# A change to a kernel

A Trainium2 kernel in Tile for eight cores. Each change is traced through the code before it is run; then its result is given, and at the end why.

## The inputs

From the reference program:

~~~python
kernel_name = 'mk_metaformer_d1_conv_nchw256_r2_8085ef'
_drawn_inputs = setup_float32
def setup_float32(seed: int=0):
    np.random.seed(seed)
    _w = jnp.asarray
    def _rec_inputs():
        import jax
        import jax.numpy as jnp
        _gk = jax.random.key(0)
        x = -0.0005153 + 1.001 * jax.random.normal(jax.random.fold_in(_gk, 1), (4, 128, 56, 56), jnp.float32)
        return x
    x = _rec_inputs()
    def _L0_conv_setup():
        import jax, jax.numpy as jnp
        import numpy as np
        B, C, G, K, S, P, R = (4, 128, 16, 7, 1, 3, 4)
        H = W = 56
        key = jax.random.key(0)
        k1, k2, k3 = jax.random.split(key, 3)
        x = jax.random.normal(k1, (B, C, H, W), jnp.float32)
        reduce_w = jax.random.normal(k2, (C // R, C), jnp.float32) * 0.05
        reduce_b = jnp.zeros((C // R,), jnp.float32)
        span_w = jax.random.normal(k3, (K * K * G, C // R), jnp.float32) * 0.05
        span_b = jnp.zeros((K * K * G,), jnp.float32)
        return {'x': x, 'reduce_w': reduce_w, 'reduce_b': reduce_b, 'span_w': span_w, 'span_b': span_b}
    _L0_conv_all = _L0_conv_setup()
    _L0_conv_in = {k: v for k, v in _L0_conv_all.items() if k in ('reduce_w', 'reduce_b', 'span_w', 'span_b')}
    del _L0_conv_all
    def _L0_ffn_setup():
        import jax, jax.numpy as jnp
        import numpy as np
        N_EXPERTS = 8
        TOP_K = 2
        key = jax.random.key(0)
        ks = jax.random.split(key, 5)
        B, T, C, E, H = (8, 1024, 128, 8, 341)
        scale = 1.0 / np.sqrt(C)
        return {'x': jax.random.normal(ks[0], (B, T, C), dtype=jnp.float32), 'router_w': jax.random.normal(ks[1], (E, C), dtype=jnp.float32) * scale, 'w1': jax.random.normal(ks[2], (E, H, C), dtype=jnp.float32) * scale, 'w2': jax.random.normal(ks[3], (E, C, H), dtype=jnp.float32) * (1.0 / np.sqrt(H)), 'w3': jax.random.normal(ks[4], (E, H, C), dtype=jnp.float32) * scale}
    _L0_ffn_all = _L0_ffn_setup()
    _L0_ffn_in = {k: v for k, v in _L0_ffn_all.items() if k in ('router_w', 'w1', 'w2', 'w3')}
    del _L0_ffn_all
    return {'x': x, 'L0_conv_reduce_w': _L0_conv_in['reduce_w'], 'L0_conv_reduce_b': _L0_conv_in['reduce_b'], 'L0_conv_span_w': _L0_conv_in['span_w'], 'L0_conv_span_b': _L0_conv_in['span_b'], 'L0_ffn_router_w': _L0_ffn_in['router_w'], 'L0_ffn_w1': _L0_ffn_in['w1'], 'L0_ffn_w2': _L0_ffn_in['w2'], 'L0_ffn_w3': _L0_ffn_in['w3']}
def setup_float32(seed=0):
    import zlib
    import numpy as np
    out = dict(_drawn_inputs(seed))
    spreads = {'L0_conv_reduce_b': (0.0, 0.1), 'L0_conv_span_b': (0.0, 0.1)}
    factors = {}
    for name, (base, spread) in spreads.items():
        noise = np.random.default_rng([zlib.crc32(name.encode()), seed]).standard_normal(out[name].shape)
        drawn = base * np.exp(spread * noise) if base else spread * noise
        out[name] = jnp.asarray(drawn.astype(out[name].dtype))
    for name, factor in factors.items():
        out[name] = (out[name] * factor).astype(out[name].dtype)
    return out
def setup_inputs():
    return {k: jnp.asarray(v).astype(jnp.bfloat16) for k, v in setup_float32(0).items()}
~~~

## The kernel

This version passes the check below.

~~~python
from contextlib import ExitStack
import concourse.bass as bass
from concourse import mybir
from concourse.kernels.custom_comms.operand import get_peer_info
from concourse.libnrt import ArmIdentity
DT = mybir.dt
AF = mybir.ActivationFunctionType
ALU = mybir.AluOpType
AX = mybir.AxisListType
BF, F32, F16 = DT.bfloat16, DT.float32, DT.float16
C, W, NE, HH = 128, 56, 8, 341
HC = 114
TOK = 784
CAP = 288
NS = NE * CAP
GC = 768
YP = 786
GA = 5
NA, NB = GA * CAP, (NE - GA) * CAP
MAGIC = 12582912.0
NT, TP = 7, 112
def input_shard_spec():
    return {"x": (("core_a", "core_b"), None, None, None)}
def kernel(tc, ins, outs):
    nc = tc.nc
    x = ins["x"]
    rw, rb = ins["L0_conv_reduce_w"], ins["L0_conv_reduce_b"]
    sw, sbias = ins["L0_conv_span_w"], ins["L0_conv_span_b"]
    wr, w1, w2, w3 = (ins["L0_ffn_" + n] for n in ("router_w", "w1", "w2", "w3"))
    out = outs[0]
    load = {"A": 0.0, "D": 0.0}
    EN = mybir.EngineType
    def evac(o, i, cols, eng=None):
        ca, cd = cols / 1.2 + 60, cols / 0.96 + 70
        if eng is None:
            eng = "A" if load["A"] + ca <= load["D"] + cd else "D"
        load[eng] += ca if eng == "A" else cd
        if eng == "A":
            nc.scalar.activation(o, i, AF.Copy)
        else:
            nc.vector.tensor_copy(o, i)
    def merge(a, b, na=1, nb=1):
        live = [a, b]
        while live[0] is not None or live[1] is not None:
            for i, n in ((0, na), (1, nb)):
                for _ in range(n):
                    if live[i] is not None and next(live[i], "end") == "end":
                        live[i] = None
    def limit(g, n):
        for _ in range(n):
            yield next(g)
    def chain(*gens):
        for g in gens:
            yield from g
    def merge_gen(a, b):
        live = [a, b]
        while live:
            for g in list(live):
                if next(g, "end") == "end":
                    live.remove(g)
            yield
    def run(g):
        for _ in g:
            pass
    with ExitStack() as es:
        cst = es.enter_context(tc.tile_pool(name="cst", bufs=1))
        wk = es.enter_context(tc.tile_pool(name="wk", bufs=2))
        psp = es.enter_context(tc.tile_pool(name="psp", bufs=8, space=bass.MemoryType.PSUM))
        def pst(shape, dtype=F32, name="ps"):
            return psp.tile(shape, dtype, name=name, tag="ps")
        order = lambda: tc.manual_schedule(engines={EN.PE, EN.Activation, EN.DVE, EN.Pool, EN.SP})
        xb = cst.tile([128, 34, W], BF, name="xb")
        idn = cst.tile([128, 128], BF, name="idn")
        eps6 = cst.tile([128, 1], F32, name="eps6")
        cen = cst.tile([128, 128], BF, name="cen")
        onesm = cst.tile([128, 128], BF, name="onesm")
        rwn = cst.tile([32, 128], BF, name="rwn")
        spn = cst.tile([98, 8, 97], BF, name="spn")
        sbn = cst.tile([8, 98], BF, name="sbn")
        hrow = cst.tile([1, 33], BF, name="hrow")
        rwT = cst.tile([128, 97], BF, name="rwT")
        wrn = cst.tile([8, 128], BF, name="wrn")
        w1n = cst.tile([HC, NE, 3, 128], BF, name="w1n", tag="s0")
        w3n = cst.tile([HC, NE, 3, 128], BF, name="w3n", tag="s1")
        w2n = cst.tile([128, NE, HH], BF, name="w2n", tag="s2")
        xn = cst.tile([128, 34, W], BF, name="xn")
        xw = cst.tile([128, 6, 34, 16], BF, name="xw", tag="s4")
        spd = cst.tile([97, 8, 160], BF, name="spd")
        def startup():
            nc.scalar.preload_act_table_set("natural_log_exp_and_others")
            pid = nc.sync.partition_id()
            hb = pid & 1
            nc.vector.memset(xb[:, 0:3, :], 0.0)
            nc.vector.memset(xb[:, 31:34, :], 0.0)
            nc.sync.dma_start(out=xb[:, bass.ds(3 - hb * 3, 31), :], in_=x[0, :, bass.ds(hb * 25, 31), :])
            nc.gpsimd.memset(idn[:], 0.0)
            nc.gpsimd.affine_select(out=idn[:], in_=idn[:], pattern=[[-1, 128]], compare_op=ALU.not_equal, fill=1.0, base=0, channel_multiplier=1)
            nc.vector.memset(eps6[:], 1e-6)
            nc.vector.tensor_scalar(cen[:], idn[:], -1.0 / 128, None, op0=ALU.add)
            nc.vector.memset(onesm[:], 1.0 / 128)
            swv = sw[:, :].rearrange("(k p) r -> p k r", p=98)
            nc.scalar.dma_start(out=spn[:, :, 0:32], in_=swv)
            nc.scalar.dma_start(out=spn[:, :, 64:96], in_=swv)
            nc.scalar.dma_start(out=rwn[:], in_=rw[:, :])
            nc.scalar.dma_start(out=sbn[:], in_=sbias[:].rearrange("(k n) -> k n", k=8))
            nc.scalar.dma_start(out=hrow[:, 0:32], in_=rb[:].rearrange("(o n) -> o n", o=1))
            nc.scalar.dma_start(out=wrn[:], in_=wr[:, :])
            nc.vector.memset(spn[:, :, 32:64], 0.0)
            nc.vector.memset(hrow[:, 32:33], 1.0)
            nc.vector.memset(rwT[:], 0.0)
            for k in range(3):
                n = min(HC, HH - k * HC)
                nc.sync.dma_start(out=w1n[0:n, :, k, :], in_=w1[:, k * HC:k * HC + n, :].rearrange("e h c -> h e c"))
                nc.sync.dma_start(out=w3n[0:n, :, k, :], in_=w3[:, k * HC:k * HC + n, :].rearrange("e h c -> h e c"))
            nc.sync.dma_start(out=w2n[:], in_=w2[:, :, :].rearrange("e c h -> c e h"))
            nc.vector.memset(xw[:, 0, :, 0:3], 0.0)
            nc.vector.memset(xw[:, 5, :, 9:16], 0.0)
            nc.vector.memset(spd[:], 0.0)
        mhalf = cst.tile([TP, NT], F32, name="mhalf")
        nc.vector.memset(mhalf[:], -0.5)
        e4 = cst.tile([128, 4, 128], BF, name="e4")
        ce4 = cst.tile([128, 4, 128], BF, name="ce4")
        rs = cst.tile([128, 4], F32, name="rs")
        wrT = cst.tile([128, 8], BF, name="wrT")
        hbias = cst.tile([97, 1], F32, name="hbias")
        def table():
            nc.scalar.preload_act_table_set("silu_and_others")
            load["A"] += 1300
            yield
        def masks():
            pt = pst([128, 8], BF)
            nc.tensor.transpose(pt[:], wrn[:], idn[0:8, 0:8])
            nc.vector.tensor_copy(wrT[:], pt[:])
            nc.vector.memset(e4[:], 0.0)
            yield
            for g in range(4):
                v = lambda t: t.rearrange("p (j g e) -> p g j e", g=4, e=8)[:, g]
                nc.vector.tensor_copy(v(e4[:, g, :]), v(idn[:]))
            yield
            nc.vector.tensor_reduce(rs[:], e4[:], axis=AX.X, op=ALU.add)
            nc.vector.tensor_scalar(rs[:], rs[:], 1.0 / 128, None, op0=ALU.mult)
            yield
            for g in range(4):
                nc.vector.tensor_scalar(ce4[:, g, :], e4[:, g, :], rs[:, g:g + 1], None, op0=ALU.subtract)
            yield
            load["D"] += 2500
        K = {}
        def band(shape, dtype, pattern, fills, name, fill0=0.0):
            t = cst.tile(shape, dtype, name=name)
            nc.gpsimd.memset(t[:], fill0)
            for base, cm, op, fill in fills:
                nc.gpsimd.affine_select(out=t[:], in_=t[:], pattern=pattern, compare_op=op, fill=fill, base=base, channel_multiplier=cm)
            K[name] = t
        def routing_consts():
            for t in every:
                nc.gpsimd.memset(t[:], 0.0)
                yield
            band([TP, TP], BF, [[1, TP]], [(0, -1, ALU.is_gt, 0.0)], "ltri", 1.0)
            K["ones1"] = cst.tile([TP, TP], BF, name="ones1")
            nc.gpsimd.memset(K["ones1"][:], 1.0)
            yield
            K["eoff"] = cst.tile([1, NT, NE], BF, name="eoff")
            for e in range(NE):
                nc.gpsimd.memset(K["eoff"][:, :, e:e + 1], float(e * CAP - 1024))
            K["tie"] = cst.tile([TP, NE], F32, name="tie")
            for e in range(NE):
                nc.gpsimd.memset(K["tie"][:, e:e + 1], 1.0 + e * 2.0 ** -20)
            yield
            io = cst.tile([TP, 144, 2 * NT], DT.int32, name="io", tag="s3")
            nc.gpsimd.iota(io[:], pattern=[[1, 144], [0, 2 * NT]], base=0, channel_multiplier=0)
            yield
            K["ia"] = cst.tile([TP, 144, 2 * NT], F16, name="ia")
            nc.gpsimd.tensor_copy(K["ia"][:], io[:])
            yield
            K["ib"] = cst.tile([TP, 16, 2 * NT], F16, name="ib")
            nc.gpsimd.tensor_scalar(K["ib"][:], K["ia"][:, 0:16, :], -1024.0, None, op0=ALU.add)
            tki = cst.tile([TP, 2, NT], DT.int32, name="tki")
            nc.gpsimd.iota(tki[:], pattern=[[0, 2], [TP, NT]], base=0, channel_multiplier=1)
            K["tk"] = cst.tile([TP, 2 * NT], F16, name="tk")
            nc.gpsimd.tensor_copy(K["tk"][:], tki[:].rearrange("p a b -> p (a b)"))
            yield
            band([16, 8, 16], F16, [[0, 8], [-1, 16]], [(0, 1, ALU.not_equal, 1.0)], "rep")
            yield
            band([TP, 8, 16], F16, [[0, 8], [-1, 16]], [(-16 * k, 1, ALU.not_equal, 1.0) for k in range(7)], "b16")
            yield
            band([TP, NT], F32, [[-16, NT]], [(0, 1, ALU.is_ge, 0.0)], "m7", 1.0)
            nc.gpsimd.affine_select(out=K["m7"][:], in_=K["m7"][:], pattern=[[16, NT]], compare_op=ALU.is_ge, fill=0.0, base=15, channel_multiplier=-1)
            yield
        def conv_weights():
            yield
            pt = pst([128, 32], BF)
            nc.tensor.transpose(pt[:], rwn[:], idn[0:32, 0:32])
            for c in (0, 64):
                nc.vector.tensor_copy(rwT[:, c:c + 32], pt[:])
            nc.vector.memset(hbias[:], 0.0)
            ph = pst([97, 1])
            for c in (0, 64):
                nc.tensor.matmul(ph[c:c + 33], lhsT=hrow[:], rhs=idn[0:1, 0:1], start=True, stop=True)
                nc.vector.tensor_copy(hbias[c:c + 33], ph[c:c + 33])
            yield
            pt = pst([98, 8], BF)
            nc.tensor.transpose(pt[:], sbn[:], idn[0:8, 0:8])
            for c in (32, 96):
                nc.vector.tensor_copy(spn[:, :, c], pt[:])
            yield
            pt = pst([97, 8, 98], BF)
            for k in range(8):
                nc.tensor.transpose(pt[:, k, :], spn[:, k, :], idn[0:98, 0:98])
            for b, o in ((0, 0), (64, 49)):
                dst = lambda p0, p1: spd[p0:p1, :, 32:144].rearrange("p k (y q) -> p k y q", q=16)[:, :, :, 0:7]
                for kk in range(8):
                    nc.vector.tensor_copy(dst(b, b + 33)[:, kk], pt[b:b + 33, kk, o:o + 49].rearrange("p (y q) -> p y q", q=7))
                    if kk % 4 == 3:
                        yield
        def ln(r0, r1):
            n = (r1 - r0) * W
            xc = pst([128, 7 * W])
            nc.tensor.matmul(xc[:, 0:n], lhsT=cen[:], rhs=xb[:, r0:r1, :].rearrange("p a b -> p (a b)"), start=True, stop=True)
            sq = wk.tile([128, 7 * W], BF, name="sq")
            nc.scalar.activation(sq[:, 0:n], xc[:, 0:n], AF.Square)
            yield
            va = pst([128, 7 * W])
            nc.tensor.matmul(va[:, 0:n], lhsT=onesm[:], rhs=sq[:, 0:n], start=True, stop=True)
            lg = wk.tile([128, 7 * W], F32, name="ln")
            nc.scalar.activation(lg[:, 0:n], va[:, 0:n], AF.Ln, bias=eps6[:, 0:1])
            nc.scalar.activation(lg[:, 0:n], lg[:, 0:n], AF.Exp, scale=-0.5)
            yield
            xnf = xn[:, r0:r1, :].rearrange("p a b -> p (a b)")
            nc.vector.tensor_tensor(xnf, in0=xc[:, 0:n], in1=lg[:, 0:n], op=ALU.mult)
            nc.gpsimd.tensor_copy(xw[:, 0, r0:r1, 3:16], xn[:, r0:r1, 0:13])
            for tx in range(1, 5):
                (nc.vector if tx < 3 else nc.gpsimd).tensor_copy(xw[:, tx, r0:r1, :], xn[:, r0:r1, 10 * tx - 3:10 * tx + 13])
            nc.gpsimd.tensor_copy(xw[:, 5, r0:r1, 0:9], xn[:, r0:r1, 47:56])
            load["A"] += 1500
            load["D"] += 1000
            yield
        w1T = cst.tile([128, NE, 3, HC], BF, name="w1T")
        w3T = cst.tile([128, NE, 3, HC], BF, name="w3T")
        w2T = cst.tile([HC, NE, 3, 128], BF, name="w2T")
        def weight_prep():
            for e in range(NE):
                for wn, wT in ((w1n, w1T), (w3n, w3T)):
                    pt = pst([128, 3, HC], BF)
                    for k in range(3):
                        n = min(HC, HH - k * HC)
                        nc.tensor.transpose(pt[:, k, 0:n], wn[0:n, e, k, :], idn[0:n, 0:n])
                    evac(wT[:, e].rearrange("p a b -> p (a b)")[:, 0:HH], pt[:].rearrange("p a b -> p (a b)")[:, 0:HH], HH)
                    yield
                pt = pst([HC, 3, 128], BF)
                for k in range(3):
                    n = min(HC, HH - k * HC)
                    nc.tensor.transpose(pt[0:n, k, :], w2n[:, e, k * HC:k * HC + n], idn[:])
                evac(w2T[0:HC, e, 0:2, :], pt[0:HC, 0:2, :], 256)
                evac(w2T[0:HC - 1, e, 2, :], pt[0:HC - 1, 2, :], 128)
                yield
        def conv(hf, res):
            r0 = 14 * hf
            h = wk.tile([97, 14, 60], BF, name="h")
            nc.gpsimd.memset(h[:, :, 56:60], 0.0)
            for k in range(2):
                ph = pst([97, 7 * W])
                nc.tensor.matmul(ph[:], lhsT=rwT[:], rhs=xn[:, r0 + 3 + 7 * k:r0 + 10 + 7 * k, :].rearrange("p a b -> p (a b)"), start=True, stop=True)
                nc.scalar.activation(h[:, 7 * k:7 * k + 7, 0:W], ph[:].rearrange("p (a b) -> p a b", b=W), AF.Identity, bias=hbias[:, 0:1])
                load["A"] += 400
                yield
            xt = wk.tile([128, 42, 128], BF, name="xt", bufs=1)
            B4 = [wk.tile([128, 4, 20, 42], BF, name="B", bufs=4) for _ in range(4)]
            def windows(i):
                t0, t1 = 8 * i, min(42, 8 * i + 8)
                pt = pst([128, 8, 128], BF)
                for t in range(t0, t1):
                    tx, ty = t // 7, t % 7
                    nc.tensor.transpose(pt[:, t - t0, :], xw[:, tx, r0 + 2 * ty:r0 + 2 * ty + 8, :].rearrange("p a b -> p (a b)"), idn[:])
                evac(xt[:, t0:t1, :], pt[:, 0:t1 - t0, :], (t1 - t0) * 128)
            for gp in range(8):
                for dy in range(2):
                    pb = [pst([128, 10, 42]) for _ in range(2)]
                    for dx in range(10):
                        for o in range(2):
                            p = 64 * o
                            st = 16 + (1 - dy) * 16 - dx
                            rhs = h[p:p + 33, dy:14:2, dx:60:10].rearrange("p y t -> p t y")
                            nc.tensor.matmul(pb[o][:, dx, :], lhsT=spd[p:p + 33, gp, st:st + 128], rhs=rhs, start=True, stop=True)
                    for o in range(2):
                        evac(B4[gp // 2][:, 2 * (gp % 2) + o, 10 * dy:10 * dy + 10, :], pb[o][:], 420)
                    yield
                if 1 <= gp < 7:
                    windows(gp - 1)
                    yield
            ur = wk.tile([128, 7, 8, W], BF, name="ur", bufs=1)
            for ty in range(7):
                pu = pst([128, 8, 60])
                for tx in range(6):
                    t = tx * 7 + ty
                    nd = 10 if tx < 5 else 6
                    for j in range(4):
                        rhs = B4[j][:, :, :, t].rearrange("p g (y d) -> p (g y) d", y=2)[:, :, 0:nd]
                        nc.tensor.matmul(pu[32 * j:32 * j + 32, :, 10 * tx:10 * tx + nd], lhsT=xt[:, t, 32 * j:32 * j + 32], rhs=rhs, start=True, stop=True, tile_position=(0, 32 * j))
                evac(ur[:, ty], pu[:, :, 0:W], 448)
                yield
            for msk, ident in ((ce4, cen), (e4, idn)):
                parts = []
                for y0, y1 in ((0, 4), (4, 7)):
                    n = (y1 - y0) * 112
                    p = pst([128, 448])
                    for g in range(4):
                        nc.tensor.matmul(p[:, 0:n], lhsT=msk[:, g, :], rhs=ur[:, y0:y1, 2 * g:2 * g + 2, :].rearrange("p a b w -> p a (b w)"), start=(g == 0), stop=False)
                    nc.tensor.matmul(p[:, 0:n], lhsT=ident[:], rhs=xb[:, r0 + 3 + 2 * y0:r0 + 3 + 2 * y1, :].rearrange("p a b -> p (a b)"), start=False, stop=True)
                    parts.append((y0 * 112, n, p))
                    yield
                res.append(parts)
        def small(n=130):
            load["D"] += n
        def front(hf, res, F):
            TC, T = res
            ones1 = K["ones1"]
            bc = lambda t: t.unsqueeze(2).to_broadcast([TP, NT, NE])
            flat = lambda t: t.rearrange("p a b -> p (a b)")
            flat2 = lambda t: t.rearrange("p j a b -> p j (a b)")
            two = lambda t: flat(t).unsqueeze(1).to_broadcast([TP, 2, NT * NE])
            t_bf = F["t_bf"] = wk.tile([128, TOK], BF, name="t_bf")
            sq = wk.tile([128, TOK], BF, name="sq2")
            hi = wk.tile([128, TOK], BF, name="hi")
            lo = wk.tile([128, TOK], BF, name="lo")
            for (o, n, p) in TC:
                nc.scalar.activation(sq[:, o:o + n], p[:, 0:n], AF.Square)
                nc.vector.tensor_copy(hi[:, o:o + n], p[:, 0:n])
                load["A"] += n / 1.2 + 60
                yield
                nc.vector.tensor_tensor(lo[:, o:o + n], in0=p[:, 0:n], in1=hi[:, o:o + n], op=ALU.subtract)
                load["D"] += 2 * n / 0.96 + 130
            pv = pst([TP, NT])
            for k in range(NT):
                s = slice(k * TP, k * TP + TP)
                nc.tensor.matmul(pv[:, k:k + 1], lhsT=sq[:, s], rhs=onesm[:, 0:1], start=True, stop=True)
            ve = wk.tile([TP, NT], F32, name="ve")
            nc.vector.tensor_scalar(ve[:], pv[:], 1e-5, None, op0=ALU.add)
            rstd = wk.tile([TP, NT], F32, name="rstd")
            nc.gpsimd.tensor_tensor(rstd[:], in0=ve[:], in1=mhalf[:], op=ALU.pow)
            rstb = wk.tile([TP, NT], BF, name="rstb")
            nc.gpsimd.tensor_copy(rstb[:], rstd[:])
            yield
            pl = pst([TP, NT, NE])
            for k in range(NT):
                s = slice(k * TP, k * TP + TP)
                nc.tensor.matmul(pl[:, k, :], lhsT=hi[:, s], rhs=wrT[:], start=True, stop=False)
                nc.tensor.matmul(pl[:, k, :], lhsT=lo[:, s], rhs=wrT[:], start=False, stop=True)
            for (o, n, p) in T:
                evac(t_bf[:, o:o + n], p[:, 0:n], n, "A")
            yield
            m1 = wk.tile([TP, NT], F32, name="m1")
            nc.vector.tensor_reduce(m1[:], pl[:], axis=AX.X, op=ALU.max)
            small()
            yield
            d = wk.tile([TP, NT, NE], F32, name="d")
            nc.vector.tensor_tensor(d[:], in0=pl[:], in1=bc(m1[:]), op=ALU.subtract)
            small()
            yield
            yield
            nc.vector.tensor_tensor(d[:], in0=d[:], in1=bc(rstd[:]), op=ALU.mult)
            small()
            yield
            dp = wk.tile([TP, NT, NE], F32, name="dp")
            nc.vector.scalar_tensor_tensor(dp[:], in0=d[:], scalar=1.0, in1=K["tie"][:].unsqueeze(1).to_broadcast([TP, NT, NE]), op0=ALU.subtract, op1=ALU.mult)
            th = wk.tile([TP, NT, NE], F32, name="th")
            nc.scalar.activation(th[:], d[:], AF.Tanh, scale=0.5)
            small()
            yield
            nc.vector.tensor_reduce(m1[:], dp[:], axis=AX.X, op=ALU.max)
            pb = [pst([128, 4, TP]) for _ in range(2)]
            for k in range(NT):
                nc.tensor.matmul(pb[k // 4][:, k % 4, :], lhsT=rstb[:, k:k + 1].to_broadcast([TP, 128]), rhs=idn[0:TP, 0:TP], start=True, stop=True)
            small()
            yield
            k12 = wk.tile([TP, 2, NT, NE], F32, name="k12")
            nc.vector.tensor_tensor(k12[:, 0], in0=dp[:], in1=bc(m1[:]), op=ALU.is_equal)
            den = wk.tile([TP, NT, NE], F32, name="den")
            nc.vector.tensor_scalar(den[:], th[:], -1.0, 1.0, op0=ALU.mult, op1=ALU.add)
            small(230)
            yield
            d2 = wk.tile([TP, NT, NE], F32, name="d2")
            nc.vector.scalar_tensor_tensor(d2[:], in0=k12[:, 0], scalar=-1e30, in1=dp[:], op0=ALU.mult, op1=ALU.add)
            nc.vector.reciprocal(den[:], den[:])
            small(550)
            yield
            m2 = wk.tile([TP, NT], F32, name="m2")
            nc.vector.tensor_reduce(m2[:], d2[:], axis=AX.X, op=ALU.max)
            ex = wk.tile([TP, NT, NE], F32, name="ex")
            nc.vector.scalar_tensor_tensor(ex[:], in0=th[:], scalar=1.0, in1=den[:], op0=ALU.add, op1=ALU.mult)
            small(260)
            yield
            sel = wk.tile([TP, NT, NE], BF, name="sel")
            nc.vector.tensor_tensor(sel[:], in0=dp[:], in1=bc(m2[:]), op=ALU.is_ge)
            tn = F["tn"] = wk.tile([128, TOK], BF, name="tn")
            nc.vector.tensor_tensor(tn[:, 0:448], in0=hi[:, 0:448], in1=flat(pb[0][:]), op=ALU.mult)
            small(660)
            yield
            pp = pst([TP, NT, NE])
            ppf, self_ = flat(pp[:]), flat(sel[:])
            nc.tensor.matmul(ppf, lhsT=K["ltri"][:], rhs=self_, start=True, stop=False)
            nc.tensor.matmul(ppf, lhsT=ones1[0:1, :], rhs=flat(K["eoff"][:]), start=False, stop=False)
            for k in range(1, NT):
                nc.tensor.matmul(ppf[:, k * NE:], lhsT=ones1[:], rhs=self_[:, 0:(NT - k) * NE], start=False, stop=(k == NT - 1))
            pc = pst([TP, NE])
            for k in range(NT):
                nc.tensor.matmul(pc[:], lhsT=ones1[:], rhs=sel[:, k, :], start=(k == 0), stop=(k == NT - 1))
            nc.vector.tensor_tensor(k12[:, 1], in0=sel[:], in1=k12[:, 0], op=ALU.subtract)
            nc.vector.tensor_tensor(tn[:, 448:784], in0=hi[:, 448:784], in1=flat(pb[1][:, 0:3, :]), op=ALU.mult)
            small(550)
            yield
            sp_ = wk.tile([TP, 2, NT, NE], F32, name="sp_")
            nc.vector.tensor_tensor(flat2(sp_[:]), in0=ppf.unsqueeze(1).to_broadcast([TP, 2, NT * NE]), in1=flat2(k12[:]), op=ALU.mult)
            z = wk.tile([TP, NT], F32, name="z")
            nc.vector.tensor_reduce(z[:], ex[:], axis=AX.X, op=ALU.add)
            small(310)
            yield
            s12 = wk.tile([TP, 2 * NT], F32, name="s12")
            nc.vector.tensor_reduce(s12[:], sp_[:].rearrange("p j a b -> p (j a) b"), axis=AX.X, op=ALU.add)
            ge = wk.tile([TP, 2, NT, NE], F32, name="ge")
            nc.vector.tensor_tensor(flat2(ge[:]), in0=two(ex[:]), in1=flat2(k12[:]), op=ALU.mult)
            small(370)
            yield
            sa = wk.tile([TP, 2 * NT], F32, name="sa")
            nc.vector.tensor_scalar(sa[:], s12[:], -7.5, 1.0 / 16, op0=ALU.add, op1=ALU.mult)
            g12 = wk.tile([TP, 2, NT], F32, name="g12")
            nc.vector.tensor_reduce(g12[:], ge[:], axis=AX.X, op=ALU.add)
            small(260)
            yield
            nc.vector.tensor_scalar(sa[:], sa[:], MAGIC, None, op0=ALU.add)
            gs = wk.tile([TP, NT], F32, name="gs")
            nc.vector.tensor_tensor(gs[:], in0=g12[:, 0], in1=g12[:, 1], op=ALU.add)
            small(160)
            yield
            sa16 = wk.tile([TP, 2 * NT], F16, name="sa16")
            nc.vector.tensor_scalar(sa16[:], sa[:], MAGIC - 64.0, None, op0=ALU.subtract)
            nc.vector.scalar_tensor_tensor(gs[:], in0=z[:], scalar=1e-9, in1=gs[:], op0=ALU.mult, op1=ALU.add)
            small(160)
            yield
            sb16 = wk.tile([TP, 2 * NT], F16, name="sb16")
            nc.vector.scalar_tensor_tensor(sb16[:], in0=sa16[:], scalar=-16.0, in1=s12[:], op0=ALU.mult, op1=ALU.add)
            oa = wk.tile([TP, 144, 2 * NT], F16, name="oa", bufs=1)
            nc.vector.tensor_tensor(oa[:], in0=K["ia"][:], in1=sa16[:].unsqueeze(1).to_broadcast([TP, 144, 2 * NT]), op=ALU.is_equal)
            small(1200)
            yield
            ob = wk.tile([TP, 16, 2 * NT], F16, name="ob")
            nc.vector.tensor_tensor(ob[:], in0=K["ib"][:], in1=sb16[:].unsqueeze(1).to_broadcast([TP, 16, 2 * NT]), op=ALU.is_equal)
            nc.vector.tensor_reduce(F["mxc"][:, hf:hf + 1], pc[:], axis=AX.X, op=ALU.max)
            nc.vector.tensor_tensor(ob[:], in0=ob[:], in1=K["tk"][:].unsqueeze(1).to_broadcast([TP, 16, 2 * NT]), op=ALU.mult)
            small(470)
            yield
            r12 = wk.tile([TP, 2 * NT, NT], F16, name="r12")
            nc.vector.scalar_tensor_tensor(r12[:], in0=s12[:].unsqueeze(2).to_broadcast([TP, 2 * NT, NT]), scalar=float(NS - 1 - 1024), in1=K["m7"][:].unsqueeze(1).to_broadcast([TP, 2 * NT, NT]), op0=ALU.min, op1=ALU.mult)
            nc.vector.reciprocal(gs[:], gs[:])
            small(280)
            yield
            pi = pst([16, 144])
            for j in range(2 * NT):
                nc.tensor.matmul(pi[:], lhsT=ob[:, :, j], rhs=oa[:, :, j], start=(j == 0), stop=(j == 2 * NT - 1))
            ok = wk.tile([TP, 2], F32, name="ok")
            nc.vector.tensor_scalar(ok[:, 0:1], F["mxc"][:, hf:hf + 1], float(CAP), None, op0=ALU.is_le)
            nc.vector.tensor_scalar(ok[:, 1:2], F["mxc"][:, hf:hf + 1], float(CAP), None, op0=ALU.is_gt)
            small(160)
            yield
            ix16 = wk.tile([16, 144], F16, name="ix16")
            nc.vector.tensor_copy(ix16[:], pi[:])
            small(220)
            yield
            pr = pst([128, 144])
            nc.tensor.matmul(pr[:], lhsT=flat(K["rep"][:]), rhs=ix16[:], start=True, stop=True)
            pq = pst([128, 2, 49])
            nc.tensor.matmul(flat(pq[:]), lhsT=flat(K["b16"][:]), rhs=flat(r12[:]), start=True, stop=True)
            gix = F["gix"] = wk.tile([128, 144], DT.uint16, name="gix")
            nc.vector.tensor_copy(gix[:], pr[:])
            xg = F["xg"] = cst.tile([128, NS], BF, name=f"xg{hf}", tag=f"s{hf}")
            for k in range(3):
                nc.gpsimd.indirect_copy(xg[:, k * GC:(k + 1) * GC], tn[:], gix[:, k * 48:k * 48 + 48], i_know_this_is_slow=True)
            small(220)
            yield
            yix = F["yix"] = wk.tile([128, 2, 2, 50], DT.uint16, name="yix")
            nc.gpsimd.memset(yix[:], 0)
            nc.vector.tensor_scalar(yix[:, 0, :, 0:49], pq[:], 1024.0, float(NA), op0=ALU.add, op1=ALU.min)
            nc.vector.tensor_scalar(yix[:, 1, :, 0:49], pq[:], 1024.0 - NA + 1, 0.0, op0=ALU.add, op1=ALU.max)
            gb = F["gb"] = wk.tile([TP, 2, NT], BF, name="gb")
            nc.vector.scalar_tensor_tensor(gb[:], in0=g12[:], scalar=ok[:, 0:1], in1=gs[:].unsqueeze(1).to_broadcast([TP, 2, NT]), op0=ALU.mult, op1=ALU.mult)
            small(400)
            ge1 = wk.tile([TP, NT, NE], F32, name="ge1")
            nc.gpsimd.tensor_tensor(ge1[:], in0=ge[:, 0], in1=ge[:, 1], op=ALU.add)
            nc.gpsimd.tensor_tensor(ge1[:], in0=ge1[:], in1=bc(gs[:]), op=ALU.mult)
            gt = F["gt"] = wk.tile([TP, NT, NE], BF, name="gt")
            nc.gpsimd.tensor_scalar(gt[:], ge1[:], ok[:, 1:2], None, op0=ALU.mult)
        def ffn(hf, F):
            xg, gb = F["xg"], F["gb"]
            ya_, yb_ = F["ya"] = cst.tile([128, NA + 1], BF, name=f"ya{hf}"), cst.tile([128, NB + 1], BF, name=f"yb{hf}")
            nc.vector.memset(ya_[:, NA:NA + 1], 0.0)
            nc.vector.memset(yb_[:, 0:1], 0.0)
            F["yg"] = {}
            F["gbc"] = gbc = cst.tile([128, 2, TOK], BF, name=f"gbc{hf}", tag=("s2", "s3")[hf])
            todo = []
            pys = {}
            def second(e, k, hh):
                m = min(HC, HH - k * HC)
                if k == 0:
                    pys[e] = pst([128, CAP])
                nc.tensor.matmul(pys[e][:], lhsT=w2T[0:m, e, k, :], rhs=hh[0:m], start=(k == 0), stop=(k == 2))
                if k == 2:
                    dst = ya_[:, e * CAP:e * CAP + CAP] if e < GA else yb_[:, 1 + (e - GA) * CAP:1 + (e - GA) * CAP + CAP]
                    evac(dst, pys.pop(e)[:], CAP)
                    if e in (GA - 1, NE - 1):
                        gather(e // GA if e < NE - 1 else 1)
            def gather(g):
                for j in range(2):
                    yg = cst.tile([128, YP], BF, name=f"yg{g}{j}")
                    nc.gpsimd.indirect_copy(yg[:], (ya_, yb_)[g][:], F["yix"][:, g, j, :], i_know_this_is_slow=True)
                    F["yg"][g, j] = yg
            for e in range(NE):
                se = slice(e * CAP, e * CAP + CAP)
                for k in range(3):
                    m = min(HC, HH - k * HC)
                    p1 = pst([HC, CAP])
                    p3 = pst([HC, CAP])
                    nc.tensor.matmul(p1[0:m], lhsT=w1T[:, e, k, 0:m], rhs=xg[:, se], start=True, stop=True)
                    nc.tensor.matmul(p3[0:m], lhsT=w3T[:, e, k, 0:m], rhs=xg[:, se], start=True, stop=True)
                    sl = wk.tile([HC, CAP], BF, name="sl", bufs=3)
                    nc.scalar.activation(sl[0:m], p1[0:m], AF.Silu)
                    load["A"] += 300
                    hh = wk.tile([HC, CAP], BF, name="hh", bufs=5)
                    nc.vector.tensor_tensor(hh[0:m], in0=sl[0:m], in1=p3[0:m], op=ALU.mult)
                    load["D"] += 370
                    todo.append((e, k, hh))
                    if len(todo) > 3:
                        second(*todo.pop(0))
                    if e in (1, 2) and k < 2:
                        j, (k0, k1_) = e - 1, ((0, 4), (4, 7))[k]
                        p = pst([128, 4, TP])
                        for kk in range(k0, k1_):
                            nc.tensor.matmul(p[:, kk - k0, :], lhsT=gb[:, j, kk:kk + 1].to_broadcast([TP, 128]), rhs=idn[0:TP, 0:TP], start=True, stop=True)
                        n = (k1_ - k0) * TP
                        evac(gbc[:, j, k0 * TP:k1_ * TP], p[:, 0:k1_ - k0, :].rearrange("p a b -> p (a b)"), n)
                    yield
            while todo:
                second(*todo.pop(0))
                yield
        def combine(hf, F, o_sb, lag):
            po = [pst([128, 392]) for _ in range(2)]
            for i in range(2):
                nc.tensor.matmul(po[i][:], lhsT=idn[:], rhs=F["t_bf"][:, 392 * i:392 * i + 392], start=True, stop=False)
            for g, j in ((0, 0), (0, 1), (1, 0), (1, 1)):
                yg = F["yg"][g, j]
                ym = wk.tile([128, TOK], BF, name="ym")
                nc.vector.tensor_tensor(ym[:], in0=yg[:, 0:TOK], in1=F["gbc"][:, j, :], op=ALU.mult)
                load["D"] += 480
                for _ in range(lag):
                    yield
                for i in range(2):
                    nc.tensor.matmul(po[i][:], lhsT=idn[:], rhs=ym[:, 392 * i:392 * i + 392], start=False, stop=(g == 1 and j == 1))
            nc.scalar.activation(o_sb[:, 0:392], po[0][:], AF.Copy)
            nc.vector.tensor_copy(o_sb[:, 392:784], po[1][:])
        def ffn_dense():
            acc = cst.tile([128, 2, TOK], F32, name="acc", tag="s4")
            nc.vector.memset(acc[:], 0.0)
            with tc.For_i(0, NE, 1) as e:
                we = bass.ds(e, 1)
                for hf in range(2):
                    tn, gt = F[hf]["tn"], F[hf]["gt"]
                    for k0, k1_ in ((0, 4), (4, 7)):
                        n = (k1_ - k0) * TP
                        s = slice(k0 * TP, k1_ * TP)
                        pg = pst([128, 4, TP])
                        for k in range(k0, k1_):
                            nc.tensor.matmul(pg[:, k - k0, :], lhsT=gt[:, k, we].to_broadcast([TP, 128]), rhs=idn[0:TP, 0:TP], start=True, stop=True)
                        tg = cst.tile([128, 448], BF, name="tg")
                        nc.vector.tensor_tensor(tg[:, 0:n], in0=tn[:, s], in1=pg[:].rearrange("p a b -> p (a b)")[:, 0:n], op=ALU.mult)
                        py = pst([128, 448])
                        for k in range(3):
                            m = min(HC, HH - k * HC)
                            p1 = pst([HC, 448])
                            p3 = pst([HC, 448])
                            nc.tensor.matmul(p1[0:m, 0:n], lhsT=w1T[:, we, k, 0:m], rhs=tn[:, s], start=True, stop=True)
                            nc.tensor.matmul(p3[0:m, 0:n], lhsT=w3T[:, we, k, 0:m], rhs=tg[:, 0:n], start=True, stop=True)
                            sl = cst.tile([HC, 448], BF, name="dsl")
                            nc.scalar.activation(sl[0:m, 0:n], p1[0:m, 0:n], AF.Silu)
                            hh = cst.tile([HC, 448], BF, name="dhh")
                            nc.vector.tensor_tensor(hh[0:m, 0:n], in0=sl[0:m, 0:n], in1=p3[0:m, 0:n], op=ALU.mult)
                            nc.tensor.matmul(py[:, 0:n], lhsT=w2T[0:m, we, k, :], rhs=hh[0:m, 0:n], start=(k == 0), stop=(k == 2))
                        nc.vector.tensor_tensor(acc[:, hf, s], in0=acc[:, hf, s], in1=py[:, 0:n], op=ALU.add)
            for hf in range(2):
                t_bf = F[hf]["t_bf"]
                nc.vector.tensor_tensor(t_bf[:], in0=t_bf[:], in1=acc[:, hf], op=ALU.add)
        every = [cst.tile([128, 8, TOK], BF, name=f"every{i}") for i in range(2)]
        PA = {(a.node_id_4, a.logical): a.pa for a in (ArmIdentity(k, n=512) for k in range(512))}
        mine = [cst.tile([128, TOK], BF, name=f"mine{i}") for i in range(2)]
        mxc = cst.tile([TP, 2], DT.int32, name="mxc")
        F = [{"mxc": mxc}, {"mxc": mxc}]
        R = [[], []]
        def send(cc, hf):
            for arm in tc.SwitchCoreId([EN.Pool], n=512):
                rank = arm.logical % 8
                root = PA[arm.node_id_4, arm.logical - rank]
                if rank:
                    to = get_peer_info(arm.pa, root)
                    cc.remote_dma(every[hf][:, rank, :], mine[hf][:], remote_sem=cc.sems[4 * hf + rank // 2], pid=to.peer_pid, routing_id=to.peer_routing_id, dma_engine_mask=to.peer_dma_mask)
                else:
                    if hf == 0:
                        cc.wait_entry_barrier(synchronizes=[every[hf][:]])
                    for b in range(4):
                        inc = sum(bin(get_peer_info(PA[arm.node_id_4, arm.logical + r], root).peer_dma_mask).count("1") for r in range(max(1, 2 * b), 2 * b + 2))
                        cc.wait_inc(cc.sems[4 * hf + b], inc, acquire=[every[hf][:, max(1, 2 * b):2 * b + 2, :]])
            o_hf = lambda b, r: out[b].rearrange("c (h y) w -> c h (y w)", h=2)[:, r, hf * TOK:hf * TOK + TOK]
            nc.sync.dma_start(out=o_hf(0, 0), in_=mine[hf][:])
            nc.sync.dma_start(out=o_hf(0, 1), in_=every[hf][:, 1, :])
            for b in range(1, 4):
                eng = nc.scalar if b == 2 and hf == 1 else nc.sync
                eng.dma_start(
                    out=out[b].rearrange("c (h y) w -> c h (y w)", h=2)[:, :, hf * TOK:hf * TOK + TOK],
                    in_=every[hf][:, 2 * b:2 * b + 2, :],
                )
        with order():
            startup()
            merge(merge_gen(merge_gen(ln(0, 7), ln(7, 14)), ln(14, 20)), conv_weights())
            merge(conv(0, R[0]), chain(ln(20, 27), ln(27, 34), table(), masks(), merge_gen(weight_prep(), routing_consts())), 1, 1)
            late = lambda f, *a: (yield from f(*a))
            g0 = chain(late(front, 0, R[0], F[0]), late(ffn, 0, F[0]))
            for _ in merge_gen(conv(1, R[1]), limit(g0, 36)):
                pass
            merge(late(front, 1, R[1], F[1]), g0, 1, 1)
            mxa = cst.tile([TP, 1], DT.int32, name="mxa")
            nc.vector.tensor_reduce(mxa[:], mxc[:], axis=AX.X, op=ALU.max)
        rv = nc.values_load(mxa[0:1, 0:1], min_val=0, max_val=2 * TOK)
        with tc.If(rv > CAP, preferred_fallthrough_block=False):
            ffn_dense()
        g1 = ffn(1, F[1])
        with tc.collective(replica_groups=[list(range(8))], shared_outs=[t[:] for t in every], sems=8) as cc:
            with order():
                for _ in range(4):
                    next(g1)
                for _ in combine(0, F[0], mine[0], 2):
                    next(g1)
            send(cc, 0)
            with order():
                run(g1)
                run(combine(1, F[1], mine[1], 0))
            send(cc, 1)
~~~

## The check

Each version is built for the chip and then run in the instruction-level simulator with its race detector on. The run must end, and the outputs must be finite and agree with the reference within bounds. A version can fail by a data race, a semaphore race, a deadlock, NaN or inf, wrong values, a read of memory that it has not written, or a refusal by the build. The simulator fills memory that was never written with NaN and refuses most reads of bytes that still belong to an earlier tile. Tile gives a tile its slot at its first write; tiles of one tag take their slots in the order in which the code first writes them, while other ready work may be reordered; a deadlock over slots is found when the kernel is built.

## Change 1, to the kernel above

~~~diff
--- before.py
+++ after.py
@@ -172,14 +172,14 @@
             K["ia"] = cst.tile([TP, 144, 2 * NT], F16, name="ia")
             nc.gpsimd.tensor_copy(K["ia"][:], io[:])
             yield
-            K["ib"] = cst.tile([TP, 16, 2 * NT], F16, name="ib")
-            nc.gpsimd.tensor_scalar(K["ib"][:], K["ia"][:, 0:16, :], -1024.0, None, op0=ALU.add)
+            K["ib"] = cst.tile([TP, 32, 2 * NT], F16, name="ib")
+            nc.gpsimd.tensor_scalar(K["ib"][:], K["ia"][:, 0:32, :], -1024.0, None, op0=ALU.add)
             tki = cst.tile([TP, 2, NT], DT.int32, name="tki")
             nc.gpsimd.iota(tki[:], pattern=[[0, 2], [TP, NT]], base=0, channel_multiplier=1)
             K["tk"] = cst.tile([TP, 2 * NT], F16, name="tk")
             nc.gpsimd.tensor_copy(K["tk"][:], tki[:].rearrange("p a b -> p (a b)"))
             yield
-            band([16, 8, 16], F16, [[0, 8], [-1, 16]], [(0, 1, ALU.not_equal, 1.0)], "rep")
+            band([128, 8, 16], F16, [[0, 8], [-1, 16]], [(-32 * k, 1, ALU.not_equal, 1.0) for k in range(4)], "rep")
             yield
             band([TP, 8, 16], F16, [[0, 8], [-1, 16]], [(-16 * k, 1, ALU.not_equal, 1.0) for k in range(7)], "b16")
             yield
@@ -253,9 +253,10 @@
                 evac(w2T[0:HC, e, 0:2, :], pt[0:HC, 0:2, :], 256)
                 evac(w2T[0:HC - 1, e, 2, :], pt[0:HC - 1, 2, :], 128)
                 yield
-        def conv(hf, res):
+        hs = {}
+        def reduce_h(hf):
             r0 = 14 * hf
-            h = wk.tile([97, 14, 60], BF, name="h")
+            h = hs[hf] = wk.tile([97, 14, 60], BF, name="h")
             nc.gpsimd.memset(h[:, :, 56:60], 0.0)
             for k in range(2):
                 ph = pst([97, 7 * W])
@@ -263,6 +264,9 @@
                 nc.scalar.activation(h[:, 7 * k:7 * k + 7, 0:W], ph[:].rearrange("p (a b) -> p a b", b=W), AF.Identity, bias=hbias[:, 0:1])
                 load["A"] += 400
                 yield
+        def conv(hf, res):
+            r0 = 14 * hf
+            h = hs[hf]
             xt = wk.tile([128, 42, 128], BF, name="xt", bufs=1)
             B4 = [wk.tile([128, 4, 20, 42], BF, name="B", bufs=4) for _ in range(4)]
             def windows(i):
@@ -318,6 +322,8 @@
             flat = lambda t: t.rearrange("p a b -> p (a b)")
             flat2 = lambda t: t.rearrange("p j a b -> p j (a b)")
             two = lambda t: flat(t).unsqueeze(1).to_broadcast([TP, 2, NT * NE])
+            yix = F["yix"] = wk.tile([128, 2, 2, 50], DT.uint16, name="yix")
+            nc.gpsimd.memset(yix[:], 0)
             t_bf = F["t_bf"] = wk.tile([128, TOK], BF, name="t_bf")
             sq = wk.tile([128, TOK], BF, name="sq2")
             hi = wk.tile([128, TOK], BF, name="hi")
@@ -442,10 +448,10 @@
             nc.vector.tensor_tensor(oa[:], in0=K["ia"][:], in1=sa16[:].unsqueeze(1).to_broadcast([TP, 144, 2 * NT]), op=ALU.is_equal)
             small(1200)
             yield
-            ob = wk.tile([TP, 16, 2 * NT], F16, name="ob")
-            nc.vector.tensor_tensor(ob[:], in0=K["ib"][:], in1=sb16[:].unsqueeze(1).to_broadcast([TP, 16, 2 * NT]), op=ALU.is_equal)
+            ob = wk.tile([TP, 32, 2 * NT], F16, name="ob")
+            nc.vector.tensor_tensor(ob[:], in0=K["ib"][:], in1=sb16[:].unsqueeze(1).to_broadcast([TP, 32, 2 * NT]), op=ALU.is_equal)
             nc.vector.tensor_reduce(F["mxc"][:, hf:hf + 1], pc[:], axis=AX.X, op=ALU.max)
-            nc.vector.tensor_tensor(ob[:], in0=ob[:], in1=K["tk"][:].unsqueeze(1).to_broadcast([TP, 16, 2 * NT]), op=ALU.mult)
+            nc.vector.tensor_tensor(ob[:], in0=ob[:], in1=K["tk"][:].unsqueeze(1).to_broadcast([TP, 32, 2 * NT]), op=ALU.mult)
             small(470)
             yield
             r12 = wk.tile([TP, 2 * NT, NT], F16, name="r12")
@@ -453,15 +459,16 @@
             nc.vector.reciprocal(gs[:], gs[:])
             small(280)
             yield
-            pi = pst([16, 144])
+            pi = pst([128, 144])
             for j in range(2 * NT):
-                nc.tensor.matmul(pi[:], lhsT=ob[:, :, j], rhs=oa[:, :, j], start=(j == 0), stop=(j == 2 * NT - 1))
+                c = j % 4
+                nc.tensor.matmul(pi[32 * c:32 * c + 32, :], lhsT=ob[:, :, j], rhs=oa[:, :, j], start=(j < 4), stop=(j >= 2 * NT - 4), tile_position=(0, 32 * c))
             ok = wk.tile([TP, 2], F32, name="ok")
             nc.vector.tensor_scalar(ok[:, 0:1], F["mxc"][:, hf:hf + 1], float(CAP), None, op0=ALU.is_le)
             nc.vector.tensor_scalar(ok[:, 1:2], F["mxc"][:, hf:hf + 1], float(CAP), None, op0=ALU.is_gt)
             small(160)
             yield
-            ix16 = wk.tile([16, 144], F16, name="ix16")
+            ix16 = wk.tile([128, 144], F16, name="ix16")
             nc.vector.tensor_copy(ix16[:], pi[:])
             small(220)
             yield
@@ -476,8 +483,7 @@
                 nc.gpsimd.indirect_copy(xg[:, k * GC:(k + 1) * GC], tn[:], gix[:, k * 48:k * 48 + 48], i_know_this_is_slow=True)
             small(220)
             yield
-            yix = F["yix"] = wk.tile([128, 2, 2, 50], DT.uint16, name="yix")
-            nc.gpsimd.memset(yix[:], 0)
+            yix = F["yix"]
             nc.vector.tensor_scalar(yix[:, 0, :, 0:49], pq[:], 1024.0, float(NA), op0=ALU.add, op1=ALU.min)
             nc.vector.tensor_scalar(yix[:, 1, :, 0:49], pq[:], 1024.0 - NA + 1, 0.0, op0=ALU.add, op1=ALU.max)
             gb = F["gb"] = wk.tile([TP, 2, NT], BF, name="gb")
@@ -558,6 +564,8 @@
         def ffn_dense():
             acc = cst.tile([128, 2, TOK], F32, name="acc", tag="s4")
             nc.vector.memset(acc[:], 0.0)
+            pg, py = pst([128, 4, TP]), pst([128, 448])
+            p1, p3 = pst([HC, 448]), pst([HC, 448])
             with tc.For_i(0, NE, 1) as e:
                 we = bass.ds(e, 1)
                 for hf in range(2):
@@ -565,16 +573,12 @@
                     for k0, k1_ in ((0, 4), (4, 7)):
                         n = (k1_ - k0) * TP
                         s = slice(k0 * TP, k1_ * TP)
-                        pg = pst([128, 4, TP])
                         for k in range(k0, k1_):
                             nc.tensor.matmul(pg[:, k - k0, :], lhsT=gt[:, k, we].to_broadcast([TP, 128]), rhs=idn[0:TP, 0:TP], start=True, stop=True)
                         tg = cst.tile([128, 448], BF, name="tg")
                         nc.vector.tensor_tensor(tg[:, 0:n], in0=tn[:, s], in1=pg[:].rearrange("p a b -> p (a b)")[:, 0:n], op=ALU.mult)
-                        py = pst([128, 448])
                         for k in range(3):
                             m = min(HC, HH - k * HC)
-                            p1 = pst([HC, 448])
-                            p3 = pst([HC, 448])
                             nc.tensor.matmul(p1[0:m, 0:n], lhsT=w1T[:, we, k, 0:m], rhs=tn[:, s], start=True, stop=True)
                             nc.tensor.matmul(p3[0:m, 0:n], lhsT=w3T[:, we, k, 0:m], rhs=tg[:, 0:n], start=True, stop=True)
                             sl = cst.tile([HC, 448], BF, name="dsl")
@@ -617,22 +621,29 @@
         with order():
             startup()
             merge(merge_gen(merge_gen(ln(0, 7), ln(7, 14)), ln(14, 20)), conv_weights())
-            merge(conv(0, R[0]), chain(ln(20, 27), ln(27, 34), table(), masks(), merge_gen(weight_prep(), routing_consts())), 1, 1)
+            run(reduce_h(0))
+            merge(conv(0, R[0]), chain(ln(20, 27), ln(27, 34), reduce_h(1), table(), masks(), merge_gen(weight_prep(), routing_consts())), 1, 1)
             late = lambda f, *a: (yield from f(*a))
-            g0 = chain(late(front, 0, R[0], F[0]), late(ffn, 0, F[0]))
-            for _ in merge_gen(conv(1, R[1]), limit(g0, 36)):
-                pass
-            merge(late(front, 1, R[1], F[1]), g0, 1, 1)
+            def stretched(g):
+                for _ in g:
+                    yield
+                    yield
+            def nothing(n):
+                for _ in range(n):
+                    yield
+            f0 = late(ffn, 0, F[0])
+            merge(conv(1, R[1]), chain(late(front, 0, R[0], F[0]), nothing(6), stretched(limit(f0, 5))))
+            merge(late(front, 1, R[1], F[1]), f0, 2, 1)
             mxa = cst.tile([TP, 1], DT.int32, name="mxa")
             nc.vector.tensor_reduce(mxa[:], mxc[:], axis=AX.X, op=ALU.max)
+            g1 = ffn(1, F[1])
+            for _ in range(4):
+                next(g1)
         rv = nc.values_load(mxa[0:1, 0:1], min_val=0, max_val=2 * TOK)
         with tc.If(rv > CAP, preferred_fallthrough_block=False):
             ffn_dense()
-        g1 = ffn(1, F[1])
         with tc.collective(replica_groups=[list(range(8))], shared_outs=[t[:] for t in every], sems=8) as cc:
             with order():
-                for _ in range(4):
-                    next(g1)
                 for _ in combine(0, F[0], mine[0], 2):
                     next(g1)
             send(cc, 0)
~~~

### Trace

1. The diff, hunk by hunk.
 - `K["ib"]` becomes `[TP, 32, 14]`. `K["rep"]` becomes `[128, 8, 16]`, filled by four selects.
 - `reduce_h(hf)` is split out of `conv`; `h` passes through the dict `hs`.
 - The `yix` tile and its memset move to the start of `front`.
 - `ob` becomes 32 wide.
 - `pi` becomes `[128, 144]`, written in four column tiles chosen by `j % 4`. `ix16` gets 128 partitions.
 - In `ffn_dense`, `pg, py, p1, p3` are created once, before the loop.
 - The driver changes: `reduce_h(0)` runs alone and `reduce_h(1)` sits in the chain. `front` 0 and five steps of `ffn` 0 are put in one `merge` with `conv(1)`. `front` 1 goes 2:1 with the rest. Four steps of `ffn` 1 precede the `If`.

2. `ib` and `ob`. `ia` has 144 rows, so `K["ia"][:, 0:32, :]` is in bounds and gives -1024..-993, exact in F16. For a slot s, `sa16` is s//16 and `sb16` is s%16 - 1024, so it lies in -1024..-1009. Slot 0 gives -1024 (row 0), slot 1000 gives -1016 (row 8), slot 2303 gives -1009 (row 15). Do rows 16..31 hold anything but zero? `is_equal` writes 0 there and the product with `tk` keeps 0. All 32 rows are written before the matmul.

3. `pi`. j=0..3 start c=0..3. j=6 goes to c=2 with both flags false. j=10,11,12,13 stop c=2,3,0,1. Each quadrant therefore gets exactly one start, first, and one stop, last. Does a start in quadrant 1 clear the bits of quadrant 0, already written in the same bank? The Trainium skill (PSUM) gives the zero region as the bank times the written quadrants, and calls groups in different quadrants of one bank independent. Each matmul writes exactly 32 partitions starting at 32c, so nothing is cleared across. Could concurrent column tiles collide? The same page allows different column tiles into one bank and forbids only different row tiles; every row position here is 0. All 128 partitions of `pi` are written before `tensor_copy(ix16[:], pi[:])`.

4. `rep`. The select fills 1 where p - 32k - q = 0, with q<16 and k=0..3. Thus row 32k+q feeds column q of all eight blocks, and rows 16..31 of each quadrant are zero. `pr` contracts K=128 on both operands. A used slot has one token in one j, so adding the four quadrants adds three zeros to an index of at most 783. The index comes out the same.

5. `reduce_h`. For hf=0 it reads `xn` rows 3..16, after `ln` has written 0..19 and `conv_weights` has written `rwT` and `hbias`. For hf=1 it reads rows 17..30, after `ln(27, 34)` in the chain. Is `hs[1]` set when `conv(1)` looks it up? The lookup runs at that generator's first `next`, after the preceding `merge` has exhausted its chain. Tag `h` has two buffers for two tiles. `Identity` runs before `table()`, under the same set as before.

6. Other reads of `conv(0)`. `windows` reaches `xw` row 2*6+7=19, covered by the three early `ln` calls. Masks finish at about chain step 6+2+1+4=13, while `ce4` is first read after 22+7 steps. Those reads are written first.

7. `yix`. The Pool memset at `front`'s start precedes the two vector writes of columns 0:49, and column 49 stays 0 for `gather`. Two buffers serve two halves, so the earlier memset waits for no slot.

8. Do eight PSUM slots suffice in code order, beside `conv(1)`? `front` has 26 yields, `nothing` 6, `conv` 33. During the first steps, four `R[0]` tiles plus `pb` (2) plus `pv` or `pl` make 7. Mid-way, `pb[1]`, `pp`, `pc` and conv's two make 5. At `conv`'s end, four `R[1]` tiles plus `p1`, `p3` make 6.
 From `f0` step 4 `pys[0]` makes 5, and with step 5's `p1`, `p3` 7. In the 2:1 merge the worst start is 4+1+2=7. When `pl` is made, 4+1+1=6, and `T` is then evacuated. Later, two `pb`, `pc`, `pys` and two of `ffn` stay at 6 or 7. No count passes 8, and each release stands earlier in code than the allocation needing it.

9. Generators. `limit` uses `next(g)` and does not close `f0`, so the second `merge` resumes at step 6. `F[0]["gb"]` and `F[0]["xg"]` exist because `chain` exhausts `front` first. `F[1]` is complete when `g1` first runs. `f0` is exhausted before `g1`, so `hh` (5) and `sl` (3) serve one stream.

10. Four steps of `g1` before the `If`. They write `ya1`/`yb1` edges, three or four `hh`, part of `gbc1` (tag s3, whose `io` was last read in `routing_consts`), and open `pys[0]`. That bank stays held over the `If`. Does the dense loop fit? 4+1=5 slots. Could its `start=True` clear `pys[0]`? Its tiles are whole other banks. `acc` takes s4 from `xw`, last read in `conv(1)`. Step 4 does not reach `gather`, so `yg` of half 0 is untouched; `combine(0)` takes eight further steps, up to 12, while the first gather is at step 18.

11. The hoisted dense tiles. Each trip writes `pg` columns 0..n before reading n; `py` starts at k=0 and is read after k=2; `p1`, `p3` start and stop each time. Reuse across trips is ordered by tracked accesses inside, and by the back-edge barrier between iterations. First writes lie within the loop though the `tile()` call is outside; nothing printed reads them after it.

12. Space. Growth is 448 B (`ib`) plus 2*448 B (`ob`), 1344 B. Constants sum near 117,600 B and `wk` near 90,400 B, about 208,000 B against about 212,992 B. In bytes, the big items are `every` 25,088, `B` 26,880, `xt` 10,752, ya/yb 9,224, s3 8,064, s0+s1 12,288, w1T/w3T/w2T 17,088, s4 6,528, `yg` 6,288, five `wk` token tags 15,680. About 5,000 B remain for rounding, at most 31 B for each small slot, roughly 2 KB. It fits.

13. Weighing. No read lacks its writer, no slot count exceeds 8, and the index arithmetic is unchanged. The riskiest new access is the interleaved accumulation in `pi`, closed by `start=(j < 4)` with 32-partition outputs. The residual doubt is the dense tiles first written inside a loop while `pys[0]` stays open. The forecast is a pass.

Verdict before the run: it passes the check (chance of passing: 82 in 100).

### Result

The version passed the check.

## Why change 1 passed

A near version deadlocked:

~~~text
concourse.bass_interp.DeadlockException: Deadlock detected!
Tile ps_2495 (needed by I-2480, BassTileConditionalBlock from kernel.py::645) is waiting for a slot of tag 'ps' (without tag= or offset=, a tile's tag is its name) of pool 'psp' (bufs=8); only 1 of that tag's slots is held (by ps_2457), but this control-flow block can't start until as many are free as its body uses.
If the tiles on a line above must be live at the same time, raise bufs= for their tag or give some of them another tag.
Core 0, ins I-2646, InstMatmult from kernel.py::552 deadlocked waiting for instruction I-2637, InstTensorTensor from kernel.py::594 to complete in instruction I-2646
[cut]
~~~

From that version to this one:

~~~diff
--- before.py
+++ after.py
@@ -565,4 +565,6 @@
             acc = cst.tile([128, 2, TOK], F32, name="acc", tag="s4")
             nc.vector.memset(acc[:], 0.0)
+            pg, py = pst([128, 4, TP]), pst([128, 448])
+            p1, p3 = pst([HC, 448]), pst([HC, 448])
             with tc.For_i(0, NE, 1) as e:
                 we = bass.ds(e, 1)
@@ -572,14 +574,10 @@
                         n = (k1_ - k0) * TP
                         s = slice(k0 * TP, k1_ * TP)
-                        pg = pst([128, 4, TP])
                         for k in range(k0, k1_):
                             nc.tensor.matmul(pg[:, k - k0, :], lhsT=gt[:, k, we].to_broadcast([TP, 128]), rhs=idn[0:TP, 0:TP], start=True, stop=True)
                         tg = cst.tile([128, 448], BF, name="tg")
                         nc.vector.tensor_tensor(tg[:, 0:n], in0=tn[:, s], in1=pg[:].rearrange("p a b -> p (a b)")[:, 0:n], op=ALU.mult)
-                        py = pst([128, 448])
                         for k in range(3):
                             m = min(HC, HH - k * HC)
-                            p1 = pst([HC, 448])
-                            p3 = pst([HC, 448])
                             nc.tensor.matmul(p1[0:m, 0:n], lhsT=w1T[:, we, k, 0:m], rhs=tn[:, s], start=True, stop=True)
                             nc.tensor.matmul(p3[0:m, 0:n], lhsT=w3T[:, we, k, 0:m], rhs=tg[:, 0:n], start=True, stop=True)
~~~

The change could most easily have broken at `with tc.If(rv > CAP, preferred_fallthrough_block=False)`. Four steps of `g1` now run before it. The fourth has `e=1, k=0`: it makes `todo` four long, calls `second(0, 0, ...)` and opens `pys[0]`. That bank is freed only by the `evac` after `k == 2`, behind the block.

The near version's message gives the deciding rule: a control-flow block "can't start until as many are free as its body uses". It names one slot held, by `ps_2457`: by the code `pys[0]`, since every other `ps` tile made before the block has its last read before it. In that version the `pst` calls stood inside the unrolled `hf` and `k0` loops: 1 + 1 + 3*2 = 8 tiles per half-pass, 32 in the body, so with seven slots free the body must have demanded all eight. The block waited for a bank whose release lay behind it. The message's matmul waiting on an `InstTensorTensor` fits that cycle.

Here `pg, py = pst([128, 4, TP]), pst([128, 448])` and `p1, p3 = pst([HC, 448]), pst([HC, 448])` cut the body to four tiles. With `pys[0]` that is five of eight. The kernel before the change kept the inner tiles but created `g1` after the `If`, so no `g1` bank was open there.

On a chip. No chip run of this version is shown, and a pass in the simulator leaves that open.

The trace in hindsight. The forecast was right. Step 10 decided it: `pys[0]` held over the `If`, "4+1=5 slots". It did not state the block's start rule, which the near version's message gives.

Step 8, "two `pb`, `pc`, pys and two of ffn stay at 6 or 7", is false: `pb[0]` is last read one step before `pc` is created. In code order the fullest set after `T` is evacuated is two `pb`, one `pys` tile, `p1`, `p3`: 5; `pc` stands with at most three others.

Four other counts of step 8 are too high, which is harmless. Both `TC` tiles are read before `pv` is made, and conv evacuates its two banks in the step that makes them, so the first steps reach 6, not 7, and mid-way 4, not 5. At the start of the 2:1 merge `TC`'s first tile is read before step 6 of `f0`, so 3+1+2=6. When `pl` is made there, only the two `T` tiles are held beside it: 3.

Step 5, "under the same set as before", is false for half 1: its `Identity` ran after `table()` before the change and now runs ahead of it. It is harmless, since the Trainium skill (ScalarE: Activation LUTs) says that identity is in every table set.

Step 10, "three or four `hh`": exactly four.

Step 12, "five `wk` token tags 15,680": there are six with `ym`, 18,816 B; the sum still fits.

The pass shows that the build finds slots for step 13's tiles first written inside the loop; whether `rv > CAP` held, and so whether the loop ran in the simulator, is not shown.

To carry over. When work that leaves a PSUM accumulation open is moved ahead of a Tile `If`, add the slots of the tag held by tiles that the block does not use to the number of that tag's tiles the block's unrolled body uses, counted as at most `bufs`, and compare the sum with `bufs`: 1+8 in the near version, 1+4 here, 0+8 in the kernel before the change.
